# Edge-attention message passing over a graph with a global softmax

A Trainium2 kernel in Tile, and a series of changes to it. Each change is traced through the code, then its result is given.

The kernel first normalises the node rows of x and projects them into a sender table `ts_d` and a receiver table `tr_d` in DRAM. `one_pass` then walks groups of 8 x 125 edges: `load` gathers sender rows by indirect DMA into "gs" tiles (7 slots), and matmuls put the edge and receiver terms into the PSUM tile `pe`. `begin` adds the sender rows and applies tanh, `end` forms logits and messages, and batches of mostly four groups share a running maximum before the weighted messages are summed by receiver. Short-lived PSUM results, among them those of `top`, `project`, `tile_bias` and `worst_ps`, share the single "mt" slot of `one_ps`. Tile inserts the semaphores and hands out the slots, and instructions wrapped in `pin` keep their written order on their engine.

## The inputs

The reference program's inputs, by name, type and shape:

~~~text
x: float32 [12500, 64]
src: int32 [412500]
dst: int32 [412500]
edge_attr_32: float32 [412500, 32]
L0_gnn_W1: float32 [160, 64]
L0_gnn_b1: float32 [64]
L0_gnn_W2: float32 [64, 64]
L0_gnn_b2: float32 [64]
L0_gnn_Wa1: float32 [160, 64]
L0_gnn_ba1: float32 [64]
L0_gnn_Wa2: float32 [64, 1]
L0_gnn_ba2: float32 [1]
L0_gnn_Wu1: float32 [128, 64]
L0_gnn_bu1: float32 [64]
L0_gnn_Wu2: float32 [64, 64]
L0_gnn_bu2: float32 [64]
~~~

## The kernel

This version passes the check below. Parts that the changes do not touch are left out, as marked.

~~~python
from contextlib import ExitStack
import concourse.bass as bass
import concourse.tile as tile
from concourse import bass_isa, mybir
from concourse._compat import with_exitstack
from concourse.masks import make_identity
F32 = mybir.dt.float32
I32 = mybir.dt.int32
AF = mybir.ActivationFunctionType
ALU = mybir.AluOpType
AX = mybir.AxisListType
ENG = mybir.EngineType
PSUM = bass.MemoryType.PSUM
DRAM = bass.MemoryType.DRAM
P = 128
EP = 125
D = 64
DE = 32
U = 64
C = 2 * U
S1 = U + 1
K = 8
G = 16
R = 32
SHIFT = 8
W = R + SHIFT
WR = 64
H = K // 2
E2 = H * EP
B = 4
NQ = 4
NC = 8
TABLES = 4
LOTS = ((0, 24), (24, 24), (48, 24), (72, 24), (96, EP - 96))
ROUNDS = 5
SLOTS = {1: ((5, 1), (4, 0), (4, 1), (3, 0), (3, 1)), 4: ((5, 0), (5, 1), (4, 0), (4, 1), (3, 0))}
ROUND = 12582912.0
QUEUES = [(ENG.SP, 8, 0, 16)]
EPS = 1e-5
NEG = -3.0e38
BIG = 3.0e38
PARTS = [("pair", 4 * C), ("we", C), ("bias", C), ("wu2h", 2 * D), ("wa2", U), ("bu2", D), ("w_bu", U),
         ("w2b", U), ("wu1a", U), ("wu2", D), ("ba2", 1)]
HALVED = 4
WHY = "a receiver's number; windows past the last node are padded"
@with_exitstack
def gnn_kernel(ctx: ExitStack, tc: tile.TileContext, n_edges, x, src, src_row, dst, dst_row, first, edge,
               weights, out):
    nc = tc.nc
    NB = x.shape[0] // P
    T = src.shape[1]
    NG = T // K
    NP = NB * P
    CB = 14 if NB % 14 == 0 else 2
    full = n_edges // EP
    const = ctx.enter_context(tc.tile_pool(name="const", bufs=1))
    dram = ctx.enter_context(tc.tile_pool(name="dram", bufs=1, space=DRAM))
    ts_d = dram.tile([NP, C], F32, name="ts_d")
    tr_d = dram.tile([NP + WR, C], F32, name="tr_d")
    hT_d = dram.tile([2 * D, NB // 2, P], F32, name="hT_d")
    bu_d = dram.tile([U, NB, P], F32, name="bu_d")
    NT = -(-NB // NC)
    bq_d = dram.tile([NT, P, P // 2 * NC], F32, name="bq_d")
    xb_d = dram.tile([NT, P, NC * D], F32, name="xb_d")
    ident = const.tile([P, P], F32, name="ident")
    make_identity(nc, ident)
    w_all = const.tile([P, sum(n for _, n in PARTS)], F32, name="w_all")
    part, at = {}, 0
    for name, n in PARTS:
        part[name] = w_all[:, at:at + n]
        at += n
    nh = sum(n for _, n in PARTS[:HALVED])
    w_pair = part["pair"].rearrange("p (r n) -> p r n", r=2)
    wu2h = part["wu2h"].rearrange("p (h d) -> p h d", h=2)
    we, bias, wa2, bu2_r, ba2_c = (part[k] for k in ("we", "bias", "wa2", "bu2", "ba2"))
    w_bu = part["w_bu"][:D + 1]
    w2b = part["w2b"][:S1]
    wu1a, wu2 = part["wu1a"][:U], part["wu2"][:U]
    src_full = const.tile([P, T], I32, name="src_sb")
    src_sb = src_full[:EP]
    base_sb = const.tile([1, NG + 1], I32, name="base_sb")
    iota_w = const.tile([P, 2, W], F32, name="iota_w")
    nc.gpsimd.iota(iota_w, pattern=[[-SHIFT, 2], [1, W]], base=0, channel_multiplier=0,
                   allow_small_or_imprecise_dtypes=True)
    iota_p = const.tile([P, 1], F32, name="iota_p")
    for r in range(0, P, R):
        nc.gpsimd.iota(iota_p[r:r + R], pattern=[[0, 1]], base=0, channel_multiplier=1,
                       allow_small_or_imprecise_dtypes=True)
    real = const.tile([EP, K], F32, name="real")
    nc.vector.memset(real, 1.0)
    nc.gpsimd.affine_select(real, real, pattern=[[-EP, K]], compare_op=ALU.is_ge, fill=0.0,
                            base=n_edges - 1 - (NG - 1) * K * EP, channel_multiplier=-1)
    unreal = const.tile([EP, K], F32, name="unreal")
    nc.vector.tensor_scalar(unreal, real, 1.0, BIG, op0=ALU.subtract, op1=ALU.mult)
    zero = const.tile([P, P], F32, name="zero")
    nc.vector.memset(zero, 0.0)
    dloc = const.tile([EP, T], F32, name="dloc")
    bj = const.tile([P, NG, 2], F32, name="bj")
    hT = const.tile([2 * D, NB // 2, P], F32, name="hT")
    far = const.tile([EP, 3], F32, name="far")
    wrong = const.tile([EP, 1], I32, name="wrong")
    gather = ctx.enter_context(tc.tile_pool(name="gather", bufs=7))
    with tc.tile_pool(name="node1", bufs=1) as node1, \
            tc.tile_pool(name="node", bufs=2) as node, \
            tc.tile_pool(name="node_ps", bufs=2, space=PSUM) as node_ps:
        x_v = x.rearrange("(p b) d -> p b d", b=NB)
        sizes = [8] + [min(CB, NB - 16 - c) for c in range(0, NB - 16, CB)] + [8] if NB > 16 else [NB]
        chunks = [(sum(sizes[:i]), n) for i, n in enumerate(sizes)]
        xcs = []
        for c, n in chunks:
            xc = node.tile([P, CB, D], F32, name="xc", bufs=min(len(chunks), 8))[:, :n, :]
            nc.sync.dma_start(xc, x_v[:, c:c + n, :])
            xcs.append(xc)
            if c == chunks[min(1, len(chunks) - 1)][0]:
                nc.sync.dma_start(w_all[:, :nh], weights[:, :nh])
                nc.sync.dma_start(w_all[:, nh:], weights[:, nh:])
        nc.sync.dma_start(src_full, src)
        nc.sync.dma_start(base_sb[:, :NG], first)
        dst_full = node1.tile([P, T], I32, name="dst_sb")
        nc.sync.dma_start(dst_full, dst)
        dst_sb = dst_full[:EP]
        base_full = node1.tile([P, NG], I32, name="base_p")
# ... lines 123 to 126 left out
        def windows():
            pin(nc.vector.tensor_tensor(dloc.rearrange("p (g k) -> p g k", k=K),
                                        dst_sb.rearrange("p (g k) -> p g k", k=K),
                                        base_p[:, :, None].to_broadcast([EP, NG, K]), ALU.subtract))
            last4 = dloc.rearrange("p (g k) -> p g k", k=K)[:, :, H:]
            pin(nc.vector.tensor_scalar(last4, last4, -float(SHIFT), None, op0=ALU.add))
            pin(nc.vector.tensor_tensor(dloc[:, T - K:], dloc[:, T - K:], real, ALU.mult))
            for h in range(2):
                pin(nc.vector.tensor_scalar(bj[:, :, h], base_full, iota_p, float(SHIFT * h),
                                            op0=ALU.add, op1=ALU.add))
            fall = node1.tile([EP, NG - 1], F32, name="fall")
            pin(nc.vector.tensor_tensor(fall, base_p[:, :NG - 1], base_p[:, 1:], ALU.subtract))
            pin(nc.vector.tensor_reduce(far[:, 2:3], fall, AX.X, ALU.max))
        eps = node1.tile([P, 1], F32, name="eps")
        nc.vector.memset(eps, EPS)
        pin(nc.scalar.activation(node1.tile([P, 1], F32, name="spare"), eps, AF.Sqrt))
        xms, sqs, rstds, hs, tss = ({} for _ in range(5))
        def squares(i):
            subtract(i)
            square(i)
        def subtract(i):
            n = chunks[i][1]
            total = node.tile([P, CB], F32, name="total")[:, :n]
            pin(nc.vector.tensor_reduce(total, xcs[i], AX.X, ALU.add))
            xm = xms[i] = node.tile([P, CB, D], F32, name="xm", bufs=3)[:, :n, :]
            pin(nc.vector.scalar_tensor_tensor(xm, total[:, :, None].to_broadcast([P, n, D]), -1.0 / D,
                                               xcs[i], op0=ALU.mult, op1=ALU.add))
        def square(i):
            n = chunks[i][1]
            sq = sqs[i] = node.tile([P, CB, D], F32, name="sq", bufs=3)[:, :n, :]
            pin(nc.scalar.activation(sq, xms[i], AF.Square))
        def totals(i):
            n = chunks[i][1]
            rstd = rstds[i] = node.tile([P, CB], F32, name="rstd")[:, :n]
            pin(nc.vector.tensor_reduce(rstd, sqs.pop(i), AX.X, ALU.add))
        def deviation(i):
            pin(nc.scalar.activation(rstds[i], rstds[i], AF.Sqrt, bias=eps, scale=1.0 / D))
        def normal(i):
            n = chunks[i][1]
            rstd = rstds.pop(i)
            pin(nc.vector.reciprocal(rstd, rstd))
            h = hs[i] = node.tile([P, CB, D], F32, name="h")[:, :n, :]
            pin(nc.vector.scalar_tensor_tensor(h, xms.pop(i), 0.0,
                                               rstd[:, :, None].to_broadcast([P, n, D]),
                                               op0=ALU.max, op1=ALU.mult))
        def transpose(i):
            c, nn = chunks[i]
            h = hs.pop(i)
            pts = []
            for b in range(0, nn, 8):
                n = min(8, nn - b)
                pt = node_ps.tile([P, 4, P], F32, name="pt")
                for k in range(n // 2):
                    pin(nc.tensor.transpose(pt[:, k, :], h[:, b + 2 * k:b + 2 * k + 2, :], ident))
                q = (c + b) // 2
                pin(nc.scalar.copy(hT[:, q:q + n // 2, :], pt[:, :n // 2, :]))
        def senders(i, first, last):
            c, nn = chunks[i]
            last = min(last, nn)
            if first == 0:
                tss[i] = node.tile([P, CB, C], F32, name="ts")[:, :nn, :]
            ts = tss[i]
            for b in range(first, last, 4):
                m = min(4, last - b)
                pn = node_ps.tile([P, 4, C], F32, name="pn", bufs=4)
# ... lines 192 to 221 left out
        for c, nn in chunks:
            tr = node.tile([P, CB, C], F32, name="tr")[:, :nn, :]
            for b in range(0, nn, 4):
                n = min(4, nn - b)
                pn = node_ps.tile([P, 4, C], F32, name="pn", bufs=4)
# ... lines 227 to 233 left out
        pin(nc.scalar.dma_start(tr_d[NP:, :], zero[:WR, :]))
        pin(nc.scalar.dma_start(hT_d, hT))
    one_pass(tc, n_edges, locals())
    again = nc.values_load(wrong[0:1, 0:1], min_val=0, max_val=1,
# ... lines 238 to 240 left out
def node_bias(tc, b, v, work, ps):
    nc = tc.nc
    NB, w_bu = v["NB"], v["w_bu"]
    n = min(4, NB - b)
    hb = work.tile([D + 1, 4, P], F32, name="hb", bufs=1)
    nc.vector.memset(hb[D:, :, :], 1.0)
    for r in range(2):
        nc.scalar.dma_start(hb[:D, r:n:2, :], v["hT_d"][r * D:(r + 1) * D, b // 2:(b + n) // 2, :])
    pb = ps.tile([P, 4, P], F32, name="mt")
    nc.tensor.matmul(pb[:U, :n, :], w_bu, hb[:, :n, :], start=True, stop=True)
    return pb[:U, :n, :]
def tile_bias(tc, c, first, v, work, ps, bus):
    nc = tc.nc
    m = min(NC, v["NB"] - c)
    if first:
        bus[c] = work.tile([U, P * NC], F32, name="bu", bufs=1)[:, :P * m]
    elif m <= 4:
        return
    i = 0 if first else 4
    n = min(4, m - i)
    pb = node_bias(tc, c + i, v, work, ps).rearrange("u b (h p) -> u h p b", h=2)
    to = bus[c].rearrange("u (h k p b) -> u k h p b", h=2, k=2, b=m // 2)
    for k in range(i // (m // 2), (i + n) // (m // 2)):
        nc.scalar.copy(to[:, k], pb[:, :, :, k * m // 2 - i:(k + 1) * m // 2 - i])
    if i + n == m:
        for h in range(2):
            nc.scalar.dma_start(v["bq_d"][c // NC, h * U:(h + 1) * U, :P // 2 * m],
                              bus[c][:, h * P // 2 * m:(h + 1) * P // 2 * m])
def halves(ap, c, n, k, NB):
    return ap.rearrange("(h p b) d -> p h b d", h=2, b=NB)[:, :, c + k * n // 2:c + (k + 1) * n // 2, :]
def tile_rest(tc, c, v, work):
    nc = tc.nc
    n = min(NC, v["NB"] - c)
    xt = work.tile([P, 4, P], F32, name="hb", bufs=1).rearrange("p a b -> p (a b)")[:, :n * D]
    for k in range(2):
        nc.scalar.dma_start(
            xt[k * P // 2:(k + 1) * P // 2].rearrange("p (h b d) -> p h b d", h=2, d=D),
            halves(v["x"], c, n, k, v["NB"]))
    xv = xt.rearrange("p (b d) -> p b d", d=D)
    nc.vector.tensor_tensor(xv, xv, v["bu2_r"][:, None, :].to_broadcast([P, n, D]), ALU.add)
    nc.scalar.dma_start(v["xb_d"][c // NC, :, :n * D], xt)
def one_pass(tc, n_edges, v):
    nc = tc.nc
    NB, T, NG, NP, NT = (v[k] for k in ("NB", "T", "NG", "NP", "NT"))
    ident, iota_w, bj, dloc, src_sb, base_sb, real, unreal, far, wrong = (
        v[k] for k in ("ident", "iota_w", "bj", "dloc", "src_sb", "base_sb", "real", "unreal",
                       "far", "wrong"))
    ts_d, tr_d, bq_d, xb_d, edge, dst_row = (
        v[k] for k in ("ts_d", "tr_d", "bq_d", "xb_d", "edge", "dst_row"))
    wa2, ba2_c, w2b, wu1a, wu2h, we, gather = (
        v[k] for k in ("wa2", "ba2_c", "w2b", "wu1a", "wu2h", "we", "gather"))
    ACTS, WINS, AHEAD = 8, 3, 2
    starts = list(range(0, NG - 11, B)) + [NG - 11, NG - 9] + list(range(NG - 7, NG))
    NS = len(starts)
# ... lines 295 to 297 left out
    with ExitStack() as ctx:
        keep = ctx.enter_context(tc.tile_pool(name="keep", bufs=1))
        NH = NP // 2
        sums = keep.tile([P, NH + 2 * W], F32, name="sums")
        stand = keep.tile([P, NH + 2 * W], F32, name="stand")
        bases = keep.tile([33, NG + 1], I32, name="bases")
# ... lines 304 to 310 left out
        nmax = keep.tile([P, NS + 1], F32, name="nmax")
        nc.vector.memset(nmax[:, 0:1], BIG)
        scale = keep.tile([P, NS], F32, name="scale")
        total = keep.tile([P, 1], F32, name="total")
        nc.vector.memset(total, 0.0)
        start = keep.tile([P, 2], F32, name="start")
        nc.vector.memset(start[:, 0:1], 0.0)
        nc.vector.memset(start[:, 1:2], BIG)
        ones = keep.tile([P, P], F32, name="ones")
        nc.vector.memset(ones, 1.0)
        inv = keep.tile([P, 1], F32, name="inv")
        eos = [keep.tile([P, NQ * H * P], F32, name=f"eo{i}") for i in range(2)]
        dbs = keep.tile([P, NQ * H * P], F32, name="dbs")
        hT = v["hT"].rearrange("d b p -> d (b p)")
        stack = keep.tile([2 * D, C], F32, name="stack")
        nc.vector.tensor_tensor(stack, v["w_pair"][:, 0, :C], v["w_pair"][:, 0, C:], ALU.add)
        half = keep.tile([P, 1], F32, name="half")
        nc.vector.memset(half[:D], 0.0)
        nc.vector.memset(half[D:], 1.0)
        w2u = keep.tile([S1, 2, U], F32, name="w2u")
        acts = [keep.tile([EP, K, S1], F32, name=f"acts{i}") for i in range(ACTS)]
        for a in acts:
            nc.vector.memset(a[:, :, U:S1], 1.0)
        wins = [keep.tile([P, 2, 2, C], F32, name=f"wins{i}") for i in range(WINS)]
# ... lines 335 to 339 left out
        with tc.tile_pool(name="work2", bufs=2) as work2, \
                tc.tile_pool(name="small", bufs=3) as small, \
                tc.tile_pool(name="pre_ps", bufs=AHEAD + 1, space=PSUM) as pre_ps, \
                tc.tile_pool(name="one_ps", bufs=1, space=PSUM) as one_ps:
            pes, gss, lgs, ps_, psums, sps, pps, ees, mts, nums, cols, alone = ({} for _ in range(12))
            w2t_ps = one_ps.tile([P, 4, P], F32, name="mt")[:U, 0, :S1]
            nc.tensor.transpose(w2t_ps, w2b, ident[:S1, :S1])
            w2t = small.tile([U, S1], F32, name="w2t", bufs=1)
            nc.vector.tensor_copy(w2t, w2t_ps)
            w2u_ps = one_ps.tile([P, 4, P], F32, name="mt")[:S1, 0, :U]
            nc.tensor.matmul(w2u_ps, w2t, wu1a, start=True, stop=True)
            for h in range(2):
                nc.vector.tensor_copy(w2u[:, h, :], w2u_ps)
            chosen = {g for g in range(8, NG - 12) if g % ROUNDS in SLOTS}
            def numbers(g):
                if g in chosen:
                    e = (g * K + K - 1) * EP
                    n = nums[g] = small.tile([P, EP], I32, name="num", bufs=3)
                    nc.sync.dma_start(n, bass.AP(tensor=v["src_row"].tensor,
                                                 offset=v["src_row"][:, e:].offset, ap=[[0, P], [1, EP]]))
            def places(g):
                if g not in chosen:
                    return
                n = nums[g]
                near = small.tile([1, EP], F32, name="near", bufs=1)
                to = small.tile([1, EP], I32, name="to", bufs=3)
                pin(nc.vector.tensor_scalar(to, n[0:1], 1, None, op0=ALU.logical_shift_right))
                m = NB // 2
                pin(nc.vector.tensor_scalar(near, to, 1.0 / m, 0.5 / m - 0.5, op0=ALU.mult, op1=ALU.add))
                pin(nc.vector.tensor_scalar(near, near, ROUND, None, op0=ALU.add))
                pin(nc.vector.tensor_scalar(near, near, ROUND, float(1 - m * P), op0=ALU.subtract, op1=ALU.mult))
                pin(nc.vector.scalar_tensor_tensor(to, to, float(P), near, op0=ALU.mult, op1=ALU.add))
                pin(nc.vector.tensor_scalar(n, n, 1, None, op0=ALU.bitwise_and))
                cols[g] = small.tile([P, EP], F32, name="cols", bufs=3), to
            def columns(g, first, n):
                if g not in chosen:
                    return
                to, at = cols[g]
                _, regs = nc.values_load_multi_w_load_instructions(
                    at[0:1, first:first + n], engines=[ENG.Activation], min_val=0, max_val=NP // 2 - 1,
                    skip_runtime_bounds_check_because=WHY)
                for i in range(n):
                    pin(nc.scalar.copy(to[:, first + i:first + i + 1], hT[:, bass.ds(regs[i], 1)]))
            def burst(g, k):
                for i in (3, 4, 5):
                    slots = SLOTS.get((g + i) % ROUNDS, ())
                    if (i, k) in slots:
                        columns(g + i, *LOTS[slots.index((i, k))])
            rows_at = {}
            dma = {ENG.SP: nc.sync, ENG.Activation: nc.scalar}
            def single(q, g):
                if g < NG - 4:
                    t = g * K + K - 1 - (g in chosen)
                    rows_at[q, g] = small.tile([1, EP], I32, name=f"one_src{q}", bufs=2)
                    nc.sync.dma_start(rows_at[q, g], v["src_row"][:, t * EP:(t + 1) * EP])
            def rows(q, g):
# ... lines 396 to 402 left out
                if at == 0:
                    rows_at.pop((q, g - every), None)
                    if (q, g) in rows_at:
                        alone[g] = work2.tile([EP, C], F32, name=f"one_gs{q}")
                if at == every // 2:
                    single(q, g + every)
                if (q, g) not in rows_at:
                    return
                a = at * n_rows
                n = min(n_rows, EP - a)
                if n <= 0:
                    return
# ... lines 415 to 419 left out
                for k in range(n):
                    pin(dma[engine].dma_start(alone[g][a + k:a + k + 1, :], ts_d[bass.ds(regs[k], 1), :]))
            at_sp, at_lo, at_hi, bus = {}, {}, {}, {}
            tr_w = bass.AP(tensor=tr_d.tensor, offset=tr_d.offset,
                           ap=[[C, NP + WR - SHIFT], [SHIFT * C, 2], [1, C]])
            def registers(g, engine, at, base=base_sb, top=NP - 1):
                n = min(NQ, NG + (base is not base_sb) - g)
                _, regs = nc.values_load_multi_w_load_instructions(
                    base[0:1, g:g + n], engines=[engine], min_val=0, max_val=top,
                    skip_runtime_bounds_check_because=WHY)
                for i in range(n):
                    at[g + i] = regs[i]
            def load(g):
                t = g * K
                if g % NQ == 0:
                    registers(g, ENG.SP, at_sp)
                gs = gss[g] = gather.tile([P, K, C], F32, name="gs")[:EP]
                for j in range(K - (g in chosen) - (g in alone)):
                    nc.gpsimd.indirect_dma_start(
                        out=gs[:, j, :], out_offset=None, in_=ts_d[:, :],
                        in_offset=bass.IndirectOffsetOnAxis(ap=src_sb[:, t + j:t + j + 1], axis=0))
                if g % NQ == 0:
                    n = min(NQ, NG - g) * E2
                    eo = eos[g // NQ % 2]
                    i = g // NQ % 2
                    db = dbs[i * WR:(i + 1) * WR].bitcast(I32)
                    for i in range(g, min(g + NQ, NG)):
                        e = slice((i - g) * E2, (i - g + 1) * E2)
                        ees[i] = eo[:, e], db[:, e]
                    nc.sync.dma_start(eo[WR:, :n],
                                      edge[:, g * E2:g * E2 + n])
                    for r in range(2):
                        nc.sync.dma_start(
                            db[r * R:(r + 1) * R, :n],
                            bass.AP(tensor=dst_row.tensor, offset=dst_row[r:r + 1, g * E2:].offset,
                                    ap=[[0, R], [1, n]]))
                eo, db = ees.pop(g)
                win = wins[g % WINS]
                for r in range(2):
                    nc.sync.dma_start(win[r * R:(r + 1) * R, :, r, :],
                                      tr_w[bass.ds(at_sp[g], R), :, :])
                for q in range(len(QUEUES)):
                    if QUEUES[q][0] == ENG.SP:
                        rows(q, g)
                for h in range(2):
                    e = slice(h * E2 // 2, (h + 1) * E2 // 2)
                    pin(nc.vector.tensor_scalar(eo[:WR, e], db[:, e], bj[g // NQ % 2 * WR:(g // NQ % 2 + 1) * WR, g, h:h + 1], None,
                                                op0=ALU.is_equal))
                pe = pes[g] = pre_ps.tile([P, K, C], F32, name="pe")[:EP]
                for q in range(H):
                    pin(nc.tensor.matmul(pe[:, 2 * q:2 * q + 2, :], eo[:, q * EP:(q + 1) * EP],
                                         win[:, q // 2, :, :], start=True,
                                         stop=q < H - 1 or g not in chosen))
                if g in chosen:
                    to, _ = cols[g]
                    pin(nc.vector.scalar_tensor_tensor(to, nums[g], half, to, op0=ALU.is_equal, op1=ALU.mult))
                    pin(nc.tensor.matmul(pe[:, K - 1, :], to, stack, start=False, stop=True))
            def begin(g):
                n = K - (g in chosen) - (g in alone)
                pin(nc.vector.tensor_tensor(gss[g][:, :n, :], pes[g][:, :n, :], gss[g][:, :n, :], ALU.add))
                if g in alone:
                    pin(nc.vector.tensor_tensor(gss[g][:, n, :], pes[g][:, n, :], alone.pop(g), ALU.add))
                if g in chosen:
                    pin(nc.vector.tensor_copy(gss[g][:, K - 1, :], pes[g][:, K - 1, :]))
                pin(nc.scalar.activation(pes[g], gss[g], AF.Tanh))
            def end(g, then=None):
                s = batch[g]
                if g == starts[s]:
                    lgs[s] = small.tile([EP, B * K], F32, name="lg")
                gs, th = gss.pop(g), pes.pop(g)
                def message():
                    pin(nc.vector.scalar_tensor_tensor(acts[g % ACTS][:, :, 0:U], th[:, :, U:C], 1.0,
                                                       gs[:, :, U:C], op0=ALU.add, op1=ALU.mult))
# ... lines 493 to 507 left out
            def top(s):
                n = size[s] * K
                lg = lgs[s]
                pin(nc.vector.tensor_tensor(lg[:, :n], lg[:, :n], ba2_c[:EP].to_broadcast([EP, n]), ALU.add))
                if s == NS - 1:
                    pin(nc.vector.tensor_tensor(lg[:, n - K:n], lg[:, n - K:n], real, ALU.mult))
                    pin(nc.vector.tensor_tensor(lg[:, n - K:n], lg[:, n - K:n], unreal, ALU.add))
                mx = small.tile([EP, 1], F32, name="mx")
                pin(nc.vector.tensor_reduce(mx, lg[:, :n], AX.X, ALU.max))
                mt = one_ps.tile([P, 4, P], F32, name="mt")[:, 0, :EP]
                pin(nc.tensor.transpose(mt, mx.to_broadcast([EP, P]), ident[:EP, :EP]))
                return mt
            def weigh(s):
                n = size[s] * K
                gm = small.tile([P, 1], F32, name="gm")
                pin(nc.vector.tensor_reduce(gm, mts.pop(s), AX.X, ALU.max, negate=True))
                pin(nc.vector.tensor_tensor(nmax[:, s + 1:s + 2], gm, nmax[:, s:s + 1], ALU.min))
                fall = small.tile([P, 1], F32, name="fall")
                pin(nc.vector.tensor_tensor(fall, nmax[:, s + 1:s + 2], nmax[:, s:s + 1], ALU.subtract))
                pin(nc.scalar.activation(scale[:, s:s + 1], fall, AF.Exp))
                p = ps_[s] = small.tile([EP, B * K], F32, name="p")
                psum = small.tile([EP, 1], F32, name="psum")
# ... lines 530 to 532 left out
            def by_node(g):
                k = (g - starts[batch[g]]) * K
                wt = work2.tile([EP, K, W], F32, name="wt")
# ... lines 536 to 541 left out
                sp = sps[g] = one_ps.tile([P, 4, P], F32, name="sp")[:S1, 0, :W]
# ... lines 543 to 545 left out
            def out_of(g):
                sp = sps[g]
                ss = sps[g] = work2.tile([S1, W], F32, name="ss")
                pin(nc.scalar.copy(ss, sp))
            def project(g):
                pp = pps[g] = one_ps.tile([P, 4, P], F32, name="mt")[:, 0, :W]
                pin(nc.tensor.matmul(pp, w2u.rearrange("s h u -> s (h u)"), sps.pop(g),
                                     start=True, stop=True))
            def put(g, part=None):
                if g % NQ == 0 and g not in at_lo:
                    registers(g, ENG.DVE, at_lo, base_lo, NH + W)
# ... lines 557 to 574 left out
            def width(t):
                return min(NC, NB - t * NC)
            def inputs(t):
                n = P // 2 * NC
                if t < 8:
                    i = (t // 4 + (NG - 1) // NQ + 1) % 2
                    bs[t], xs[t] = eos[i][:, t % 4 * n:(t % 4 + 1) * n], hT[:, t * n:(t + 1) * n]
                else:
                    gs = gather.tile([P, K, C], F32, name="gs").rearrange("p k c -> p (k c)")
                    bs[t], xs[t] = gs[:, :n], gs[:, n:]
                m = width(t)
                bs[t], xs[t] = bs[t][:, :P // 2 * m], xs[t][:, :m * D]
                nc.sync.dma_start(bs[t], bq_d[t, :, :P // 2 * m])
                nc.sync.dma_start(xs[t], xb_d[t, :, :m * D])
            at, weighed = [None, None], [0]
            def weigh_upto(s):
                while weighed[0] <= s:
                    weigh(weighed[0])
                    weighed[0] += 1
            def totals(s):
                pin(nc.vector.scalar_tensor_tensor(total[:EP], total[:EP], scale[:EP, s:s + 1], psums.pop(s),
                                                   op0=ALU.mult, op1=ALU.add))
# ... lines 597 to 617 left out
            for g in range(NG):
# ... lines 619 to 627 left out
                if g < 4:
                    w = -(-(NH + 2 * W) // 4)
                    for k, table in enumerate((sums, stand)):
                        piece = table[:, g * w:min((g + 1) * w, NH + 2 * W)]
                        pin(nc.scalar.activation(
                            piece, start[:, k:k + 1].to_broadcast([P, piece.shape[1]]), AF.Copy))
                if more:
                    next(more)
# ... lines 636 to 640 left out
                if more:
# ... lines 642 to 645 left out
                burst(g, 1)
                if batch[g] and g == starts[batch[g]]:
                    weigh_upto(batch[g] - 1)
                if g in (NG - 15, NG - 9, NG - 7, NG - 5):
# ... lines 650 to 652 left out
                    if g == starts[batch[g]] + size[batch[g]] - 1:
                        weigh_upto(batch[g])
                for t in {NG - 5: [0, 1], NG - 4: [2, 3], NG - 2: range(4, NT)}.get(g, []):
                    inputs(t)
                if g == min(30, NG):
                    pin(nc.vector.tensor_reduce(far[:, 0:1], dloc, AX.X, ALU.max))
                    pin(nc.vector.tensor_scalar(far[:, 0:1], far[:, 0:1], -float(R - 1), None,
                                                op0=ALU.add))
                if g == min(40, NG):
                    pin(nc.vector.tensor_reduce(far[:, 1:2], dloc, AX.X, ALU.min, negate=True))
                if g == min(44, NG):
                    worst = small.tile([EP, 1], F32, name="worst", bufs=1)
                    pin(nc.vector.tensor_reduce(worst, far, AX.X, ALU.max))
                    worst_ps = one_ps.tile([P, 4, P], F32, name="mt")[:EP, 0, :EP]
                    pin(nc.tensor.transpose(worst_ps, worst.to_broadcast([EP, EP]), ident[:EP, :EP]))
                if g == min(45, NG):
                    pin(nc.vector.tensor_reduce(worst, worst_ps, AX.X, ALU.max))
                    pin(nc.vector.tensor_scalar(wrong, worst, 0.0, None, op0=ALU.is_gt))
                if g >= 16 and g // 8 - 2 < NT:
                    c = (g // 8 - 2) * NC
                    if g % 8 in (1, 5):
                        tile_bias(tc, c, g % 8 == 1, v, work2, one_ps, bus)
                    elif g % 8 == 3:
                        tile_rest(tc, c, v, work2)
            tc.mark_branch_hint_location("again", "LikelyTaken",
                                         engines=[ENG.SP, ENG.DVE, ENG.PE, ENG.Activation])
            two, one = at[1], at[0]
            end(NG - 1, then=lambda: put(two))
            out_of(one)
# ... lines 682 to 689 left out
            free = [gather.tile([P, K, C], F32, name="gs").rearrange("p k c -> p (k c)") for _ in range(2)]
            free.append(hT[:, 8 * P // 2 * NC:8 * P // 2 * NC + K * C])
            uts, outs = ([f[:, i * P // 2 * NC:(i + 1) * P // 2 * NC] for f in free] for i in range(2))
            free_ps = [pre_ps.tile([P, K, C], F32, name="pe").rearrange("p k c -> p (k c)") for _ in range(3)]
# ... lines 694 to 696 left out
            def factor(t):
                n = width(t)
                if t in (1, 2):
                    acts_ps.append(one_ps.tile([P, 4, P], F32, name=(None, "sp", "mt")[t]).rearrange("p k c -> p (k c)"))
                fac = facs[t] = acts_ps[t % 3][:, :P // 2 * n]
                pin(nc.scalar.activation(fac.rearrange("u (p b) -> u p b", b=n),
                                         fv[:, :, t * NC:t * NC + n], AF.Exp, bias=last, scale=-1.0))
            def first(t):
                n = width(t)
                fac, ut = facs.pop(t), uts[t % 3][:, :P // 2 * n]
                for k in range(2):
                    pin(nc.vector.scalar_tensor_tensor(
                        ut.rearrange("u (k p i) -> u k p i", k=2, i=n // 2)[:, k],
                        sv[:, :, t * NC + k * n // 2:t * NC + (k + 1) * n // 2], inv,
                        fac.rearrange("u (p k i) -> u k p i", k=2, i=n // 2)[:, k],
                        op0=ALU.mult, op1=ALU.mult))
                pin(nc.gpsimd.tensor_tensor(ut, ut, bs.pop(t), ALU.add))
            def silu(t):
                n = P // 2 * width(t)
                ut, th = uts[t % 3][:, :n], acts_ps[t % 3][:, :n]
                pin(nc.scalar.activation(th, ut, AF.Tanh, scale=0.5))
                pin(nc.vector.scalar_tensor_tensor(ut, th, 1.0, ut, op0=ALU.add, op1=ALU.mult))
            def second(t):
                n = width(t) // 2
                uv = uts[t % 3][:, :P * n].rearrange("u (m i) -> u i m", i=n)
                po = pos[t] = free_ps[1 + t % 2][:, :H * 2 * D].rearrange("p (i h d) -> p i h d", h=2, d=D)[:, :n]
                for i in range(n):
                    pin(nc.tensor.matmul(po[:, i, :, :], uv[:, i], wu2h, start=True, stop=True))
            def rest(t):
                n = width(t)
                res = outs[t % 3][:, :n * D]
                rv, xv = (a.rearrange("p (h i d) -> p i h d", h=2, d=D) for a in (res, xs.pop(t)))
                pin(nc.vector.tensor_tensor(rv, pos.pop(t), xv, ALU.add))
                for k in range(2):
                    nc.sync.dma_start(
                        halves(v["out"], t * NC, n, k, NB),
                        res[k * P // 2:(k + 1) * P // 2].rearrange("p (h b d) -> p h b d", h=2, d=D))
            all_ps = one_ps.tile([P, 4, P], F32, name="mt")[:, 0, :]
# ... lines 735 to 752 left out
def general(tc, n_edges, v, dst):
# ... lines 754 to 759 left out
    with ExitStack() as ctx:
        keep = ctx.enter_context(tc.tile_pool(name="keep_g", bufs=1))
        act_d = dram.tile([EP, T, S1], F32, name="act_d")
        sum_d = [dram.tile([NP + P, S1], F32, name=f"sum_d{r}") for r in range(TABLES)]
        before = keep.tile([EP, EP], F32, name="before")
# ... lines 765 to 767 left out
        spare = keep.tile([EP, 1], F32, name="spare")
        nc.gpsimd.iota(spare, pattern=[[0, 1]], base=NP, channel_multiplier=1,
                       allow_small_or_imprecise_dtypes=True)
        dst_sb = keep.tile([EP, T], I32, name="dst_g")
        nc.sync.dma_start(dst_sb, dst)
        dstf = keep.tile([EP, T], F32, name="dstf")
        nc.vector.tensor_copy(dstf, dst_sb)
        logit = keep.tile([EP, T], F32, name="logit")
        zero = keep.tile([P, 9 * S1], F32, name="zero_g")
# ... lines 777 to 783 left out
        with tc.tile_pool(name="bu_g", bufs=2) as work, \
                tc.tile_pool(name="bu_g_ps", bufs=2, space=PSUM) as bu_ps:
            for b in range(0, NB, 4):
                n = min(4, NB - b)
                bu = work.tile([U, 4, P], F32, name="bu_g")[:, :n, :]
                nc.scalar.copy(bu, node_bias(tc, b, v, work, bu_ps))
                nc.sync.dma_start(bu_d[:, b:b + n, :], bu)
        with tc.tile_pool(name="gather_g", bufs=2) as gather, \
                tc.tile_pool(name="edge_g", bufs=2) as work, \
                tc.tile_pool(name="edge_g_ps", bufs=2, space=PSUM) as edge_ps:
            for g in range(0, T, G):
                ng = min(G, T - g)
                et = work.tile([DE, 2, G // 2 * EP], F32, name="et")
# ... lines 797 to 799 left out
                act = work.tile([EP, G, S1], F32, name="act")
                nc.vector.memset(act[:, :, U:S1], 1.0)
                for k in range(0, ng, K):
                    gs = gather.tile([EP, K, C], F32, name="gs_g")
                    gd = gather.tile([EP, K, C], F32, name="gd_g")
# ... lines 805 to 810 left out
                    pe = edge_ps.tile([P, K, C], F32, name="pe_g")[:EP]
# ... lines 812 to 818 left out
                    att = work.tile([EP, K, U], F32, name="att_g")
# ... lines 820 to 828 left out
        top = keep.tile([P, 1], F32, name="top")
        nc.vector.memset(top, NEG)
        nc.vector.tensor_reduce(top[:EP], logit, AX.X, ALU.max)
        top_all = keep.tile([P, 1], F32, name="top_all")
# ... lines 833 to 835 left out
        total = keep.tile([P, 1], F32, name="total_g")
        nc.vector.memset(total, 0.0)
        nc.vector.tensor_reduce(total[:EP], logit, AX.X, ALU.add)
        inv = keep.tile([P, 1], F32, name="inv_g")
        nc.gpsimd.partition_all_reduce(inv, total, P, bass_isa.ReduceOp.add)
        nc.vector.reciprocal(inv, inv)
        with tc.tile_pool(name="sums_g", bufs=2) as work, \
                tc.tile_pool(name="sums_g_ps", bufs=2, space=PSUM) as sums_ps:
            for g in range(0, T, G):
                ng = min(G, T - g)
                act = work.tile([EP, G, S1], F32, name="act")
                nc.sync.dma_start(act[:, :ng, :], act_d[:, g:g + ng, :])
                for k in range(0, ng, K):
                    t = g + k
                    mine = dstf[:, t:t + K]
                    row = sums_ps.tile([P, K, P], F32, name="row")[:EP, :, :EP]
# ... lines 852 to 854 left out
                    same = work.tile([EP, K, EP], F32, name="same")
                    nc.vector.tensor_tensor(same, row, mine[:, :, None].to_broadcast([EP, K, EP]), ALU.is_equal)
                    weight = work.tile([EP, K, EP], F32, name="weight")
# ... lines 858 to 860 left out
                    later = work.tile([EP, K], F32, name="later")
                    nc.vector.tensor_reduce(later, same, AX.X, ALU.max)
                    away = work.tile([EP, K], F32, name="away")
                    nc.vector.tensor_scalar(away, mine, -1.0, spare, op0=ALU.mult, op1=ALU.add)
                    nc.vector.tensor_tensor(away, away, later, ALU.mult)
                    to = work.tile([EP, K], I32, name="to")
                    nc.vector.tensor_tensor(to, away, mine, ALU.add)
                    ps = sums_ps.tile([P, K, P], F32, name="ps_g")[:EP]
# ... lines 869 to 871 left out
                    sm = work.tile([EP, K, S1], F32, name="sm")
# ... lines 873 to 881 left out
        with tc.tile_pool(name="upd_g", bufs=2) as work, \
                tc.tile_pool(name="upd_g_ps", bufs=2, space=PSUM) as upd_ps:
            for c in range(0, NB, CB):
                part = work.tile([P, TABLES, CB, S1], F32, name="part")
# ... lines 886 to 889 left out
                xc = work.tile([P, CB, D], F32, name="xc_g")
                nc.sync.dma_start(xc, x_v[:, c:c + CB, :])
                res = work.tile([P, CB, D], F32, name="res_g")
                for b in range(0, CB, 4):
                    n = min(4, CB - b)
                    pa = upd_ps.tile([S1, 4, P], F32, name="pa")
                    for i in range(n):
                        nc.tensor.transpose(pa[:, i, :], part[:, 0, b + i, :], ident)
                    sT = work.tile([S1, 4, P], F32, name="sT")
                    nc.vector.tensor_copy(sT[:, :n, :], pa[:, :n, :])
                    pg = upd_ps.tile([U, 4, P], F32, name="pg")
                    nc.tensor.matmul(pg[:, :n, :], w2b, sT[:, :n, :], start=True, stop=True)
                    aT = work.tile([U, 4, P], F32, name="aT")
                    nc.vector.tensor_scalar(aT[:, :n, :], pg[:, :n, :], inv[:U], None, op0=ALU.mult)
                    pu = upd_ps.tile([U, 4, P], F32, name="pu_g")
                    nc.tensor.matmul(pu[:, :n, :], wu1a, aT[:, :n, :], start=True, stop=True)
                    uT = work.tile([U, 4, P], F32, name="uT_g")
                    bb = work.tile([U, 4, P], F32, name="bb_g")
# ... lines 908 to 910 left out
                    po = upd_ps.tile([P, 4, D], F32, name="po_g")
# ... lines 912 to 917 left out
_WEIGHTS = ["W1", "b1", "W2", "b2", "Wa1", "ba1", "Wa2", "ba2", "Wu1", "bu1", "Wu2", "bu2"]
def _laid_out(w):
# ... lines 920 to 922 left out
    for r in range(2):
        for h in range(2):
            at = (2 * r + h) * C
            part["pair"][h * D:(h + 1) * D, at:at + C] = first[r * D:(r + 1) * D]
    for r in (0, 64, 96):
        part["we"][r:r + DE] = first[2 * D:]
    part["bias"][:] = np.concatenate([w["ba1"], w["b1"]])
    for h in range(2):
        part["wu2h"][h * U:(h + 1) * U, h * D:(h + 1) * D] = w["Wu2"]
    part["wa2"][:] = w["Wa2"].reshape(-1)
    part["bu2"][:] = w["bu2"]
    part["ba2"][:] = w["ba2"]
    part["w_bu"][:D + 1] = np.concatenate([w["Wu1"][:D], w["bu1"][None]])
    part["w2b"][:S1] = np.concatenate([w["W2"], w["b2"][None]])
    part["wu1a"][:U] = w["Wu1"][D:]
    part["wu2"][:U] = w["Wu2"]
    return np.concatenate([part[k] for k, _ in PARTS], axis=1)
def kernel(x, src, dst, edge_attr_32, **weights):
    import numpy as np
    import concourse.bacc as bacc
    from concourse.bass_utils import run_bass_kernel_spmd
    x, src, dst, edge = (np.asarray(a) for a in (x, src, dst, edge_attr_32))
    n, e = x.shape[0], src.shape[0]
    nb = -(-n // P)
    t = -(-e // (EP * K)) * K
    def padded(a, rows, mode="constant"):
        return np.pad(a, [(0, rows - a.shape[0])] + [(0, 0)] * (a.ndim - 1), mode=mode)
    dst_row = padded(dst, t * EP, "edge")
# ... lines 951 to 963 left out
    args = [nc.dram_tensor(k, v.shape, mybir.dt.from_np(v.dtype), kind="ExternalInput").ap()
            for k, v in arrays.items()]
    out = nc.dram_tensor("out_0_dram", (nb * P, D), F32, kind="ExternalOutput").ap()
# ... lines 967 to 971 left out
~~~

## The check

Each version is built for the chip and then run in the instruction-level simulator with its race detector on. The run must end, and the outputs must be finite and agree with the reference within bounds. A version can fail by a data race (a PSUM bank conflict among them), a semaphore race, a deadlock, NaN or inf, wrong values, a read of memory that it has not written, or a refusal by the build. The simulator fills memory that was never written with NaN and refuses most reads of bytes that still belong to an earlier tile. Tile gives a tile its slot at its first write; tiles of one tag take their slots in the order in which the code first writes them, while other ready work may be reordered; a deadlock over slots is found when the kernel is built.

## Change 1, to the kernel above

~~~diff
--- before.py
+++ after.py
@@ -40,7 +40,7 @@
 NEG = -3.0e38
 BIG = 3.0e38
 PARTS = [("pair", 4 * C), ("we", C), ("bias", C), ("wu2h", 2 * D), ("wa2", U), ("bu2", D), ("w_bu", U),
-         ("w2b", U), ("wu1a", U), ("wu2", D), ("ba2", 1)]
+         ("w2b", U), ("wu1a", U), ("wu2", D), ("ba2", 1), ("w_bup", 2 * U), ("bu1", 1)]
 HALVED = 4
 WHY = "a receiver's number; windows past the last node are padded"
 @with_exitstack
@@ -74,6 +74,7 @@
     wu2h = part["wu2h"].rearrange("p (h d) -> p h d", h=2)
     we, bias, wa2, bu2_r, ba2_c = (part[k] for k in ("we", "bias", "wa2", "bu2", "ba2"))
     w_bu = part["w_bu"][:D + 1]
+    w_bup, bu1 = part["w_bup"], part["bu1"]
     w2b = part["w2b"][:S1]
     wu1a, wu2 = part["wu1a"][:U], part["wu2"][:U]
     src_full = const.tile([P, T], I32, name="src_sb")
@@ -242,15 +243,16 @@
     nc = tc.nc
     NB, w_bu = v["NB"], v["w_bu"]
     n = min(4, NB - b)
-    hb = work.tile([D + 1, 4, P], F32, name="hb", bufs=1)
+    hb = work.tile([D + 1, 4, P], F32, name="hb")
     nc.vector.memset(hb[D:, :, :], 1.0)
     for r in range(2):
-        nc.scalar.dma_start(hb[:D, r:n:2, :], v["hT_d"][r * D:(r + 1) * D, b // 2:(b + n) // 2, :])
+        nc.sync.dma_start(hb[:D, r:n:2, :], v["hT_d"][r * D:(r + 1) * D, b // 2:(b + n) // 2, :])
     pb = ps.tile([P, 4, P], F32, name="mt")
     nc.tensor.matmul(pb[:U, :n, :], w_bu, hb[:, :n, :], start=True, stop=True)
     return pb[:U, :n, :]
 def tile_bias(tc, c, first, v, work, ps, bus):
     nc = tc.nc
+    pin = tc.keep_in_program_order
     m = min(NC, v["NB"] - c)
     if first:
         bus[c] = work.tile([U, P * NC], F32, name="bu", bufs=1)[:, :P * m]
@@ -258,27 +260,42 @@
         return
     i = 0 if first else 4
     n = min(4, m - i)
-    pb = node_bias(tc, c + i, v, work, ps).rearrange("u b (h p) -> u h p b", h=2)
+    pb = ps.tile([P, 4, P], F32, name="mt")[:, :n // 2, :]
+    pin(nc.tensor.matmul(pb, v["w_bup"], v["hT"][:, (c + i) // 2:(c + i + n) // 2, :], start=True, stop=True))
     to = bus[c].rearrange("u (h k p b) -> u k h p b", h=2, k=2, b=m // 2)
-    for k in range(i // (m // 2), (i + n) // (m // 2)):
-        nc.scalar.copy(to[:, k], pb[:, :, :, k * m // 2 - i:(k + 1) * m // 2 - i])
-    if i + n == m:
-        for h in range(2):
-            nc.scalar.dma_start(v["bq_d"][c // NC, h * U:(h + 1) * U, :P // 2 * m],
-                              bus[c][:, h * P // 2 * m:(h + 1) * P // 2 * m])
+    for b in range(i, i + n):
+        r, k = b % 2, b // (m // 2)
+        if b >= i + 2 and m // 2 > 1:
+            continue
+        q = 2 if m // 2 > 1 else 1
+        rows = slice(r * U, (r + 1) * U)
+        at = b - k * (m // 2)
+        pin(nc.vector.tensor_scalar(
+            to[:, k, :, :, at:at + 2 * q - 1:2],
+            pb[rows, (b - i) // 2:(b - i) // 2 + q, :].rearrange("u q (h p) -> u h p q", h=2),
+            v["bu1"][rows], None, op0=ALU.add))
+def tile_bias_out(tc, c, v, bus):
+    m = min(NC, v["NB"] - c)
+    for h in range(2):
+        tc.nc.sync.dma_start(v["bq_d"][c // NC, h * U:(h + 1) * U, :P // 2 * m],
+                             bus[c][:, h * P // 2 * m:(h + 1) * P // 2 * m])
 def halves(ap, c, n, k, NB):
     return ap.rearrange("(h p b) d -> p h b d", h=2, b=NB)[:, :, c + k * n // 2:c + (k + 1) * n // 2, :]
-def tile_rest(tc, c, v, work):
+def tile_rest(tc, c, step, v, work, rest):
     nc = tc.nc
     n = min(NC, v["NB"] - c)
-    xt = work.tile([P, 4, P], F32, name="hb", bufs=1).rearrange("p a b -> p (a b)")[:, :n * D]
-    for k in range(2):
-        nc.scalar.dma_start(
-            xt[k * P // 2:(k + 1) * P // 2].rearrange("p (h b d) -> p h b d", h=2, d=D),
-            halves(v["x"], c, n, k, v["NB"]))
-    xv = xt.rearrange("p (b d) -> p b d", d=D)
-    nc.vector.tensor_tensor(xv, xv, v["bu2_r"][:, None, :].to_broadcast([P, n, D]), ALU.add)
-    nc.scalar.dma_start(v["xb_d"][c // NC, :, :n * D], xt)
+    if step == 0:
+        xt = rest[c] = work.tile([P, 4 * P], F32, name="xt", bufs=1)[:, :n * D]
+        for k in range(2):
+            nc.sync.dma_start(
+                xt[k * P // 2:(k + 1) * P // 2].rearrange("p (h b d) -> p h b d", h=2, d=D),
+                halves(v["x"], c, n, k, v["NB"]))
+    elif step == 1:
+        xv = rest[c].rearrange("p (b d) -> p b d", d=D)
+        tc.keep_in_program_order(
+            nc.vector.tensor_tensor(xv, xv, v["bu2_r"][:, None, :].to_broadcast([P, n, D]), ALU.add))
+    else:
+        nc.sync.dma_start(v["xb_d"][c // NC, :, :n * D], rest.pop(c))
 def one_pass(tc, n_edges, v):
     nc = tc.nc
     NB, T, NG, NP, NT = (v[k] for k in ("NB", "T", "NG", "NP", "NT"))
@@ -419,7 +436,7 @@
                     pin(one)
                 for k in range(n):
                     pin(dma[engine].dma_start(alone[g][a + k:a + k + 1, :], ts_d[bass.ds(regs[k], 1), :]))
-            at_sp, at_lo, at_hi, bus = {}, {}, {}, {}
+            at_sp, at_lo, at_hi, bus, rest = {}, {}, {}, {}, {}
             tr_w = bass.AP(tensor=tr_d.tensor, offset=tr_d.offset,
                            ap=[[C, NP + WR - SHIFT], [SHIFT * C, 2], [1, C]])
             def registers(g, engine, at, base=base_sb, top=NP - 1):
@@ -665,15 +682,17 @@
                     pin(nc.vector.tensor_reduce(worst, far, AX.X, ALU.max))
                     worst_ps = one_ps.tile([P, 4, P], F32, name="mt")[:EP, 0, :EP]
                     pin(nc.tensor.transpose(worst_ps, worst.to_broadcast([EP, EP]), ident[:EP, :EP]))
-                if g == min(45, NG):
+                if g == min(47, NG):
                     pin(nc.vector.tensor_reduce(worst, worst_ps, AX.X, ALU.max))
                     pin(nc.vector.tensor_scalar(wrong, worst, 0.0, None, op0=ALU.is_gt))
                 if g >= 16 and g // 8 - 2 < NT:
                     c = (g // 8 - 2) * NC
                     if g % 8 in (1, 5):
                         tile_bias(tc, c, g % 8 == 1, v, work2, one_ps, bus)
-                    elif g % 8 == 3:
-                        tile_rest(tc, c, v, work2)
+                    elif g % 8 == 7:
+                        tile_bias_out(tc, c, v, bus)
+                    elif g % 8 in (0, 3, 6):
+                        tile_rest(tc, c, g % 8 // 3, v, work2, rest)
             tc.mark_branch_hint_location("again", "LikelyTaken",
                                          engines=[ENG.SP, ENG.DVE, ENG.PE, ENG.Activation])
             two, one = at[1], at[0]
@@ -933,6 +952,9 @@
     part["bu2"][:] = w["bu2"]
     part["ba2"][:] = w["ba2"]
     part["w_bu"][:D + 1] = np.concatenate([w["Wu1"][:D], w["bu1"][None]])
+    for r in range(2):
+        part["w_bup"][r * D:(r + 1) * D, r * U:(r + 1) * U] = w["Wu1"][:D]
+    part["bu1"][:, 0] = np.tile(w["bu1"], 2)
     part["w2b"][:S1] = np.concatenate([w["W2"], w["b2"][None]])
     part["wu1a"][:U] = w["Wu1"][D:]
     part["wu2"][:U] = w["Wu2"]
~~~

The change computes node biases from hT in SBUF with a paired weight, moves their DMAs to the sync queue, splits tile_rest into steps and reads worst_ps two groups later. Two things are to be checked: whether the one_ps "mt" slot is released by worst_ps before pinned work depends on its next tile, and whether tile_bias writes every block of bus[c] in its place.

`one_ps` is opened with `bufs=1`, so "mt" is one slot. At g = 44 the pinned transpose writes `worst_ps`; its only reader, the reduce into `worst`, now stands at g = 47. At g = 45 `tile_bias` runs, and its matmul, now pinned on PE, needs that slot. Its pinned `tensor_scalar` on the Vector engine reads `pb`, and the reduce is pinned behind it there. The matmul waits for the reduce, the reduce for the `tensor_scalar`, and that for the matmul: the circle is closed.

For m = 8 the bus blocks are in place: at i = 0, rows 0-63 give blocks 0 and 2 and rows 64-127 blocks 1 and 3; i = 4 fills k = 1.

A second circle is met sooner, at the first call, g = 17. `tile_bias` ends the body, and the tail `end(NG - 1, then=lambda: put(two))` shows a body ending with a projected group not yet put. Its `pp` is an "mt" tile too, and `put`, with registers on `ENG.DVE`, queues behind the same `tensor_scalar`. Being earlier in program order, it stops the build.

Verdict: it deadlocks.

Result: the version deadlocked.

~~~text
DeadlockException: Deadlock detected!
Tile mt_5094 (needed by I-5095, InstMatmult from kernel.py::264) is waiting for a slot of tag 'mt' (without tag= or offset=, a tile's tag is its name) of pool 'one_ps' (bufs=1); all of that tag's slots are held by mt_4995.
Tile gs_6609 (needed by I-6612, InstDMACopy from kernel.py::455) is waiting for a slot of tag 'gs' (without tag= or offset=, a tile's tag is its name) of pool 'gather' (bufs=7); all of that tag's slots are held by gs_4637, gs_4911, gs_5188, gs_5497, gs_5765, gs_6061, gs_6327.
Tile num_6410 (needed by I-6411, InstDMACopy from kernel.py::375) is waiting for a slot of tag 'num' (without tag= or offset=, a tile's tag is its name) of pool 'small' (bufs=3); all of that tag's slots are held by num_4147, num_4993, num_5579.
[cut]
~~~

## Change 2, to the kernel above

~~~diff
--- before.py
+++ after.py
@@ -36,6 +36,7 @@
 SLOTS = {1: ((5, 1), (4, 0), (4, 1), (3, 0), (3, 1)), 4: ((5, 0), (5, 1), (4, 0), (4, 1), (3, 0))}
 ROUND = 12582912.0
 QUEUES = [(ENG.SP, 8, 0, 16)]
+RAW = 4
 EPS = 1e-5
 NEG = -3.0e38
 BIG = 3.0e38
@@ -100,6 +101,14 @@
     far = const.tile([EP, 3], F32, name="far")
     wrong = const.tile([EP, 1], I32, name="wrong")
     gather = ctx.enter_context(tc.tile_pool(name="gather", bufs=7))
+    raw_src = const.tile([P, RAW * K], I32, name="raw_src")
+    nc.scalar.dma_start(raw_src, src[:, :RAW * K])
+    raws = [gather.tile([P, K, C], F32, name="gs") for _ in range(RAW)]
+    for g in range(RAW):
+        for j in range(K):
+            nc.gpsimd.indirect_dma_start(
+                out=raws[g].rearrange("p k c -> p (k c)")[:EP, j * D:(j + 1) * D], out_offset=None, in_=x[:, :],
+                in_offset=bass.IndirectOffsetOnAxis(ap=raw_src[:EP, g * K + j:g * K + j + 1], axis=0))
     with tc.tile_pool(name="node1", bufs=1) as node1, \
             tc.tile_pool(name="node", bufs=2) as node, \
             tc.tile_pool(name="node_ps", bufs=2, space=PSUM) as node_ps:
@@ -137,7 +146,7 @@
             fall = node1.tile([EP, NG - 1], F32, name="fall")
             pin(nc.vector.tensor_tensor(fall, base_p[:, :NG - 1], base_p[:, 1:], ALU.subtract))
             pin(nc.vector.tensor_reduce(far[:, 2:3], fall, AX.X, ALU.max))
-        eps = node1.tile([P, 1], F32, name="eps")
+        eps = const.tile([P, 1], F32, name="eps")
         nc.vector.memset(eps, EPS)
         pin(nc.scalar.activation(node1.tile([P, 1], F32, name="spare"), eps, AF.Sqrt))
         xms, sqs, rstds, hs, tss = ({} for _ in range(5))
@@ -429,12 +438,36 @@
                     skip_runtime_bounds_check_because=WHY)
                 for i in range(n):
                     at[g + i] = regs[i]
+            def features(g):
+                gs = gss[g] = v["raws"][g][:EP]
+                xg, xm = (gs[:, h * H:(h + 1) * H, :].rearrange("p k (r d) -> p (k r) d", d=D) for h in range(2))
+                total = small.tile([EP, K], F32, name="raw_t", bufs=1)
+                pin(nc.vector.tensor_reduce(total, xg, AX.X, ALU.add))
+                pin(nc.vector.scalar_tensor_tensor(xm, total[:, :, None].to_broadcast([EP, K, D]), -1.0 / D, xg,
+                                                   op0=ALU.mult, op1=ALU.add))
+                pin(nc.scalar.activation(xg, xm, AF.Square))
+                rstd = small.tile([EP, K], F32, name="raw_r", bufs=1)
+                pin(nc.vector.tensor_reduce(rstd, xg, AX.X, ALU.add))
+                pin(nc.scalar.activation(rstd, rstd, AF.Sqrt, bias=v["eps"][:EP], scale=1.0 / D))
+                pin(nc.vector.reciprocal(rstd, rstd))
+                pin(nc.vector.scalar_tensor_tensor(xg, xm, 0.0, rstd[:, :, None].to_broadcast([EP, K, D]),
+                                                   op0=ALU.max, op1=ALU.mult))
+                pt = one_ps.tile([P, 4, P], F32, name="mt")[:, :, :EP]
+                for q in range(H):
+                    pin(nc.tensor.transpose(pt[:, q, :], xg[:, 2 * q:2 * q + 2, :], ident[:EP, :EP]))
+                to = raw_to[g] = v["raws"][g][:, H:, :EP]
+                pin(nc.scalar.copy(to, pt))
+            raw_to = {}
             def load(g):
                 t = g * K
                 if g % NQ == 0:
                     registers(g, ENG.SP, at_sp)
-                gs = gss[g] = gather.tile([P, K, C], F32, name="gs")[:EP]
-                for j in range(K - (g in chosen) - (g in alone)):
+                if g < RAW:
+                    features(g)
+                else:
+                    gss[g] = gather.tile([P, K, C], F32, name="gs")[:EP]
+                gs = gss[g]
+                for j in range(0 if g < RAW else K - (g in chosen) - (g in alone)):
                     nc.gpsimd.indirect_dma_start(
                         out=gs[:, j, :], out_offset=None, in_=ts_d[:, :],
                         in_offset=bass.IndirectOffsetOnAxis(ap=src_sb[:, t + j:t + j + 1], axis=0))
@@ -469,14 +502,20 @@
                 for q in range(H):
                     pin(nc.tensor.matmul(pe[:, 2 * q:2 * q + 2, :], eo[:, q * EP:(q + 1) * EP],
                                          win[:, q // 2, :, :], start=True,
-                                         stop=q < H - 1 or g not in chosen))
+                                         stop=g >= RAW and (q < H - 1 or g not in chosen)))
+                    if g < RAW:
+                        pin(nc.tensor.matmul(pe[:, 2 * q:2 * q + 2, :], raw_to[g][:, q, :], v["w_pair"][:, 0],
+                                             start=False, stop=True))
                 if g in chosen:
                     to, _ = cols[g]
                     pin(nc.vector.scalar_tensor_tensor(to, nums[g], half, to, op0=ALU.is_equal, op1=ALU.mult))
                     pin(nc.tensor.matmul(pe[:, K - 1, :], to, stack, start=False, stop=True))
             def begin(g):
                 n = K - (g in chosen) - (g in alone)
-                pin(nc.vector.tensor_tensor(gss[g][:, :n, :], pes[g][:, :n, :], gss[g][:, :n, :], ALU.add))
+                if g < RAW:
+                    pin(nc.vector.tensor_copy(gss[g], pes[g]))
+                else:
+                    pin(nc.vector.tensor_tensor(gss[g][:, :n, :], pes[g][:, :n, :], gss[g][:, :n, :], ALU.add))
                 if g in alone:
                     pin(nc.vector.tensor_tensor(gss[g][:, n, :], pes[g][:, n, :], alone.pop(g), ALU.add))
                 if g in chosen:
~~~

The change gathers raw x rows for the first RAW groups, normalises and transposes them in features, and adds their projection to pe by matmul instead of gathering ts_d rows. Two things are to be checked: whether raw_to and w_pair give pe exactly the sender term that ts_d would supply, and whether the early raws tiles leave the gather slots and "mt" usable in written order.

`places` decodes a sender number as p * NB + b, the row order of `x_v`, so `x[:, :]` indexed by `raw_src` yields the sender's own row. `features` repeats the node phase on it: mean removed, Square, Sqrt with `eps` and 1.0 / D, reciprocal, max with 0 times `rstd`. Transpose q puts row 2 * q + h on partitions from h * D, and `_laid_out` puts `first[:D]` at rows h * D, columns h * C of `w_pair[:, 0]`. Slices 2 * q and 2 * q + 1 therefore get their sender terms. Each start=False matmul follows its start=True partner, before the next start=True clears bits in that bank, so both terms add and `begin` copies the sum.

Four `raws` tiles and loads 4 to 6 fill the seven "gs" slots; load 7 takes the slot that `end(0)` frees. Each `pt` is freed by `nc.scalar.copy(to, pt)`, written right after its transposes and needing nothing later. `starts` begins 0, 4, so `top(0)` and `weigh(0)` need the logits of groups 0 to 3; no `top` or `project` tile precedes group 3's `pt`.

Verdict: it passes the check.

Result: the version passed the check.

## Change 3, on top of change 2

~~~diff
--- before.py
+++ after.py
@@ -503,9 +503,10 @@
                     pin(nc.tensor.matmul(pe[:, 2 * q:2 * q + 2, :], eo[:, q * EP:(q + 1) * EP],
                                          win[:, q // 2, :, :], start=True,
                                          stop=g >= RAW and (q < H - 1 or g not in chosen)))
-                    if g < RAW:
-                        pin(nc.tensor.matmul(pe[:, 2 * q:2 * q + 2, :], raw_to[g][:, q, :], v["w_pair"][:, 0],
-                                             start=False, stop=True))
+                    for i in range(2 if g < RAW else 0):
+                        h = slice(i * D, (i + 1) * D)
+                        pin(nc.tensor.matmul(pe[:, 2 * q + i, :], raw_to[g][h, q, :], stack[h], start=False,
+                                             stop=i == 1))
                 if g in chosen:
                     to, _ = cols[g]
                     pin(nc.vector.scalar_tensor_tensor(to, nums[g], half, to, op0=ALU.is_equal, op1=ALU.mult))
~~~

The change replaces each raw-feature matmul against w_pair by two 64-row matmuls against the halves of stack, one per pe slice, with stop set only on the second. Two things are to be checked: whether each half of stack holds the sender weights matching that half of raw_to, and whether both slices, 2 * q included, accumulate onto the first matmul and may then be read.

For r = 0 `_laid_out` writes `first[:D]` at rows h * D, columns h * C, and `stack` adds the two C-wide column halves of `w_pair[:, 0]`. Both row halves of `stack` thus carry the sender weights. Partitions 0-63 of `raw_to` hold row 2 * q and 64-127 hold row 2 * q + 1, so operand, weight and slice match.

The start=True matmul covers both slices and sets their bits, so both start=False matmuls would add. The Trainium skill's PSUM page states that `last_mm` has no effect on hardware, so the missing stop on slice 2 * q loses no sum.

The two new matmuls each contract 64 rows, from partitions 0 and 64: two row tiles of the array. A slice is 128 fp32, so at q = 0 slices 0 and 1 lie in one 512-column bank, both on partitions 0-124. `pin` fixes only their issue order, and the code writes no wait between them. The TensorE page of the Trainium skill has such tiles run concurrently, and its PSUM page makes two row tiles of one tiling mode writing one bank and quadrant a collision, error 1004 from four columns up. In `load(0)`, at q = 0, the second of these two writes to `pe` races the first.

Verdict: it fails with a data race.

Result: the version failed with a data race.

~~~text
PsumBankConflict: PSUM bank conflict (core 0): PE WRITE(pe_821) and the earlier PE WRITE(pe_821) both use PSUM bank 0, partitions 0-31, and nothing orders them: the earlier instruction is PE instruction #155 and engine PE is only synchronized with PE instructions through #153. PSUM collision: two Tensor Engine matmuls from different row tiles (stationary operands at SBUF partitions 0 and 64, tiling mode 64x128) write the same PSUM bank quadrant (partitions 0-124 and 0-124) without ordering. The PE array runs different row tiles of one tiling mode concurrently; on trn2 this is NRT error 1004 (PSUM_COLLISION) at 4 or more fp32 columns per matmul and silently wrong sums at 1-2 columns. Order the two with a semaphore wait, or put them on different banks. (neuron-cc's scheduler fences such pairs, in a pass concourse does not run; Tile serializes the accesses to each PSUM bank.)
[cut]
~~~
